# A change to a kernel

A Trainium2 kernel in raw Bass. Each change is traced through the code before it is run; then its result is given, and at the end why.

## The inputs

From the reference program:

~~~python
kernel_name = 'mk_gnn_ffn_d4_gnn_r32_4947c1'
~~~

The reference program's inputs, by name, type and shape:

~~~text
x: float32 [3125, 256]
src: int32 [50000]
dst: int32 [50000]
edge_weight: float32 [50000]
node_vec: float32 [3125]
L0_gnn_W: float32 [256, 256]
L0_ffn_gate_w: float32 [256, 8]
L0_ffn_gate_b: float32 [8]
L0_ffn_w1: float32 [8, 256, 1024]
L0_ffn_b1: float32 [8, 1024]
L0_ffn_w2: float32 [8, 1024, 256]
L0_ffn_b2: float32 [8, 256]
L1_gnn_W: float32 [3, 256, 256]
L1_gnn_b: float32 [3, 256]
L1_ffn_Wr: float32 [256, 8]
L1_ffn_W1s: float32 [256, 1024]
L1_ffn_b1s: float32 [1024]
L1_ffn_W2s: float32 [1024, 256]
L1_ffn_b2s: float32 [256]
L1_ffn_W1p: float32 [8, 256, 1024]
L1_ffn_b1p: float32 [8, 1024]
L1_ffn_W2p: float32 [8, 1024, 256]
L1_ffn_b2p: float32 [8, 256]
L2_gnn_W: float32 [256, 256]
L2_gnn_b: float32 [256]
L2_gnn_gamma: float32 [256]
L2_gnn_beta: float32 [256]
L2_ffn_router_w1: float32 [256, 128]
L2_ffn_router_b1: float32 [128]
L2_ffn_router_w2: float32 [128, 6]
L2_ffn_router_b2: float32 [6]
L2_ffn_expert_w1: float32 [6, 256, 256]
L2_ffn_expert_b1: float32 [6, 256]
L2_ffn_expert_w2: float32 [6, 256, 256]
L2_ffn_expert_b2: float32 [6, 256]
L2_ffn_expert_w3: float32 [6, 256, 256]
L2_ffn_expert_b3: float32 [6, 256]
L3_gnn_gat_w: float32 [256, 256]
L3_gnn_gat_a_src: float32 [4, 64]
L3_gnn_gat_a_tgt: float32 [4, 64]
L3_gnn_gat_b: float32 [256]
L3_gnn_ln_local_g: float32 [256]
L3_gnn_ln_local_b: float32 [256]
L3_gnn_ln_global_g: float32 [256]
L3_gnn_ln_global_b: float32 [256]
L3_gnn_ln2_g: float32 [256]
L3_gnn_ln2_b: float32 [256]
L3_gnn_in_proj_w: float32 [512, 256]
L3_gnn_conv_w: float32 [256, 4]
L3_gnn_conv_b: float32 [256]
L3_gnn_x_proj_w: float32 [48, 256]
L3_gnn_dt_proj_w: float32 [256, 16]
L3_gnn_dt_proj_b: float32 [256]
L3_gnn_A_log: float32 [256, 16]
L3_gnn_D_param: float32 [256]
L3_gnn_out_proj_w: float32 [256, 256]
L3_gnn_wl: float32 [256, 256]
L3_gnn_wg: float32 [256, 256]
L3_gnn_ff1_w: float32 [512, 256]
L3_gnn_ff1_b: float32 [512]
L3_gnn_ff2_w: float32 [256, 512]
L3_gnn_ff2_b: float32 [256]
L3_ffn_W1: float32 [256, 1024]
L3_ffn_b1: float32 [1024]
L3_ffn_Wg: float32 [1024, 8]
L3_ffn_bg: float32 [8]
L3_ffn_Wd: float32 [8, 1024, 256]
L3_ffn_bd: float32 [8, 256]
~~~

## The kernel

This version passes the check below. Parts that the changes do not touch are left out, as marked.

~~~python
from contextlib import ExitStack
import concourse.bass as bass
from concourse import mybir
ALU = mybir.AluOpType
ACT = mybir.ActivationFunctionType
F32 = mybir.dt.float32
BF16 = mybir.dt.bfloat16
I32 = mybir.dt.int32
U32 = mybir.dt.uint32
AX_X = mybir.AxisListType.X
RMAX = bass.bass_isa.ReduceOp.max
P = 128
N_NODES = 3125
D = 256
KD = D // P
NT = (N_NODES + P - 1) // P
NP = NT * P
LAST = N_NODES - (NT - 1) * P
G = 5
NG = NT // G
N_EDGES = 50000
EP, EC = 125, 400
SLOT_TILES = (N_EDGES + NT * (P - 1)) // P
RING = 16
HALF = RING // 2
ST = (SLOT_TILES + RING - 1) // RING * RING
SP_ = ST + RING
# ... lines 28 to 30 left out
MAX_BLOCKS = 48
HEADS, STATES, TAPS, RANK = 4, 16, 4, 16
CH = 400
NCH = NP // CH
TC = 640
NTC = NP // TC
STEP = RING // 2
STEPS = ST // STEP
ROW = D + HEADS
DEAD = NP - 1
PARTS = 3
ds, ts = bass.ds, bass.ts
# ... lines 43 to 45 left out
    def __init__(self, nc, name):
        self.nc, self.name, self.ctx, self.nums = nc, name, ExitStack(), []
        self.free = {kind: iter(numbers) for kind, numbers in SEMAPHORES.items()}
    def __enter__(self):
        return self
    def sem(self, name, kind="engine"):
        s = self.ctx.enter_context(self.nc.semaphore(f"{self.name}_{name}", next(self.free[kind])))
        self.nums.append(s.num)
        return s
    def sems(self, name, n, kind="engine"):
        return [self.sem(f"{name}{i}", kind) for i in range(n)]
    def row_dmas(self, n, each):
        return [RowDma(self.nc, j, each) for j in range(n)]
    def sb(self, name, shape, dt=F32):
        return self.ctx.enter_context(self.nc.sbuf_tensor(f"{self.name}_{name}", shape, dt))
    def ps(self, name, shape, dt=F32):
        return self.ctx.enter_context(self.nc.psum_tensor(f"{self.name}_{name}", shape, dt))
# ... lines 63 to 68 left out
class RowDma:
    values = {}
    def __init__(self, nc, j, each):
        self.sem = nc.row_dma[j]
        self.start = self.values.get(j, 0)
        self.values[j] = self.start + each
    def wait(self, eng, count):
        eng.wait_ge(self.sem, self.start + count)
class Chain:
    def __init__(self, eng, sem):
        self.eng, self.sem, self.n = eng, sem, 0
    def __call__(self, ins):
        self.n += 1
        ins.then_inc(self.sem, 1)
        self.eng.wait_ge(self.sem, self.n)
def load_constants(nc, k, x):
    with Phase(nc, "init") as ph:
        ld, dv, gp = ph.sems("ld", 2, "hardware"), ph.sem("dv"), ph.sem("gp")
# ... lines 87 to 90 left out
            def _(sp):
                sp.dma_start(k.x[:, 0:NT - 1, :], x[0:(NT - 1) * P, :].rearrange("(t p) d -> p t d", p=P)).then_inc(ld[0], 16)
                sp.wait_ge(dv, 1)
                sp.dma_start(k.x[0:LAST, NT - 1, :], x[(NT - 1) * P:N_NODES, :]).then_inc(ld[1], 16)
                sp.wait_ge(ld[0], 16)
                sp.wait_ge(ld[1], 16)
# ... lines 97 to 125 left out
GROUP = 5
def sort_edges(nc, k, src, dst, weight, by_src, by_dst, rec, xbuf, noise, vrow_dram, table, eps=1e-5):
    with Phase(nc, "es") as ph:
        ld, filled, back = ph.sems("ld", 3, "hardware"), ph.sem("filled", "hardware"), ph.sem("back", "hardware")
        cleared, stored = ph.sem("cleared", "hardware"), ph.sems("stored", G, "hardware")
        nld, vst, vld = ph.sem("nld", "hardware"), ph.sem("vst", "hardware"), ph.sem("vld", "hardware")
        placed, passed = [RowDma(nc, RING + h, 8 * EC) for h in range(2)], ph.sem("passed")
# ... lines 133 to 135 left out
        valued, vturned, rooted, root, rowed, measured, moved_on = (ph.sem(n) for n in ("valued", "vturned", "rooted", "root", "rowed", "stats", "onward"))
# ... lines 137 to 152 left out
        earlier, tied = ph.sb("earlier", [P, P]), ph.sb("tied", [P, P])
        below, upto, ties = (ph.sb(n, [P, NT]) for n in ("below", "upto", "ties"))
        st, stage = ph.sb("st", [P, NT, 6]), ph.sb("stage", [P, G, D])
        mean, var, dif, rstd = (ph.sb(n, [P, NT]) for n in ("mean", "var", "dif", "rstd"))
        pt, pown, ppos = ph.ps("pt", [P, 2, 512]), ph.ps("pown", [P, 512]), ph.ps("ppos", [P, 512])
        pdeg, pval, pturn = ph.ps("pdeg", [P, 2, 512]), ph.ps("pval", [P, 512]), ph.ps("pturn", [P, 512])
        vrow, less = k.t[:, 0, :], k.t[:, 1, :]
        groups = EC // GROUP
# ... lines 161 to 189 left out
            def _(g):
                g.wait_ge(filled, 16)
                g.wait_ge(slots, 1)
                for c in range(EC):
                    if c % HALF == 0 and c >= RING:
                        placed[c // HALF % 2].wait(g, 16 * HALF * (c // RING))
                        g.sem_inc(passed, 1)
                    g.indirect_dma_start(rec, bass.IndirectOffsetOnAxis(ap=tgt[:, c:c + 1], axis=0), recs[:, c, :], None).then_inc(placed[c // HALF % 2].sem, 16)
# ... lines 198 to 389 left out
def normalise(nc, name, k, scale=None, table=None, keep=False, dest=None, eps=1e-5, spill=None):
    with Phase(nc, name) as ph:
        dve, root, ready = ph.sem("dve"), ph.sem("root"), ph.sem("ready")
        tdone, evac, stored = ph.sems("tdone", G), ph.sems("evac", G), ph.sems("stored", G, "hardware")
        st = ph.sb("st", [P, NT, 6])
        mean, var, dif, rstd = (ph.sb(n, [P, NT]) for n in ("mean", "var", "dif", "rstd"))
        stage = ph.sb("stage", [P, G, D])
        pt = ph.ps("pt", [P, G, 512])
        spilled = ph.sem("spilled", "hardware")
# ... lines 399 to 432 left out
            def _(a):
                a.wait_ge(dve, NT + 7)
                a.activation(rstd[:, :], var[:, :], ACT.Sqrt).then_inc(root, 1)
                if dest is not None:
                    with a.Fori(0, NG) as i:
                        for j in range(G):
                            a.wait_ge(tdone[j], i + 1)
                            a.copy(dest[:, :, ds((i * G + j) * P, P)], pt[:, j, 0:D].rearrange("p (k n) -> p k n", k=KD)).then_inc(evac[j], 1)
# ... lines 441 to 452 left out
                def _(sp):
                    sp.dma_start(spill, k.x).then_inc(spilled, 16)
                    sp.wait_ge(spilled, 16)
            if table is not None:
                @b.sync
                def _(sp):
                    with sp.Fori(0, NG) as i:
                        for j in range(G):
                            sp.wait_ge(ready, i * G + j + 1)
                            sp.dma_start(table[ds((i * G + j) * P, P), 0:D], stage[:, j, :]).then_inc(stored[j], 16)
                    for s in stored:
                        sp.wait_ge(s, 16 * NG)
# ... lines 465 to 467 left out
def aggregate(nc, name, k, lists, table, acc, clear):
    gi, kl, wl, own = lists
    iters = ST // RING
    with Phase(nc, name) as ph:
        staged, landed, passed = ph.sem("staged"), ph.row_dmas(RING, 16 * iters), ph.sem("passed")
        oh_ready, summed, added = ph.sem("oh"), ph.sem("summed"), ph.sem("added")
        ix = ph.sb("ix", [P, RING], U32)
        rows, oh = ph.sb("rows", [P, RING, D]), ph.sb("oh", [P, RING, P])
        NB = 4
# ... lines 477 to 479 left out
            def _(g):
                with g.Fori(0, iters) as i:
                    for j in range(RING):
                        if j % HALF == 0:
                            g.wait_ge(staged, 2 * i + j // HALF + 1)
                            g.sem_inc(passed, 1)
                        g.indirect_dma_start(rows[:, j, :], None, table,
                                             bass.IndirectOffsetOnAxis(ap=ix[:, j:j + 1], axis=0)).then_inc(landed[j].sem, 16)
# ... lines 488 to 528 left out
def transform(nc, name, k, acc, w, mode, bias=None, table=None):
    with Phase(nc, name) as ph:
        ld, inn, mul, fin, passed = ph.sems("ld", 2, "hardware"), ph.sems("inn", G), ph.sems("mul", G), ph.sem("fin"), ph.sem("passed")
        free, ready = ph.sems("free", G), ph.sem("ready")
        tdone, evac, stored = ph.sems("tdone", G), ph.sem("evac"), ph.sems("stored", G, "hardware")
        wsb = ph.sb("w", [P, KD, D])
        ast = ph.sb("ast", [P, G, KD, P])
        tmp, out = ph.sb("tmp", [P, G, D]), ph.sb("out", [P, G, D])
        bb = ph.sb("bb", [P, D])
        pz = ph.ps("pz", [P, G, 512])
# ... lines 539 to 618 left out
BLOCK = 2 * P
# ... lines 620 to 624 left out
def logits(nc, name, k, hidden, w, bias, E, lg, act=None, w_in=None, b_in=None):
    C = NP // NG
    H = C // 2
    FT = hidden // P
    MB = min(4, 2 * FT)
    with Phase(nc, name) as ph:
        ld = ph.sem("ld", "hardware")
        mid, mid_act = ph.sem("mid"), ph.sem("mid_act")
        passed = ph.sem("passed")
        mul, evac, tr, put = ph.sem("mul"), ph.sem("evac"), ph.sem("tr"), ph.sem("put")
        wsb, bsb = ph.sb("w", [P, FT, E]), ph.sb("b", [E, 1])
        lst = ph.sb("lst", [E, C])
        pl, pt = ph.ps("pl", [P, 2, 512]), ph.ps("pt", [P, 512])
# ... lines 638 to 644 left out
            def _(sp):
                sp.dma_start(wsb[:, :, :], w.rearrange("(f p) e -> p f e", p=P)).then_inc(ld, 16)
                if bias is not None:
                    sp.dma_start(bsb[:, :], bias.rearrange("(e a) -> e a", a=1)).then_inc(ld, 16)
                if w_in is not None:
                    sp.dma_start(win[:, :, :], w_in.rearrange("(k p) f -> p k f", p=P)).then_inc(ld, 16)
                    sp.dma_start(bin_[:, :], b_in).then_inc(ld, 16)
# ... lines 652 to 693 left out
            def _(v):
                with v.Fori(0, NG) as i:
                    v.wait_ge(tr, i + 1)
                    v.tensor_copy(lg[:, ds(i * G, G), :], pt[:, 0:G * E].rearrange("p (t e) -> p t e", e=E)).then_inc(put, 1)
# ... lines 698 to 711 left out
class SharedExpert:
    HALF = G * P // 2
# ... lines 714 to 719 left out
        self.ph, self.py = ph.ps("sh_ph", [P, 2, 512]), ph.ps("sh_py", [P, 2, 512])
        self.ld, self.raised, self.bent, self.given, self.added, self.biased = (
            ph.sem("sh_ld", "hardware"), ph.sem("sh_raised"), ph.sem("sh_bent"), ph.sem("sh_given"), ph.sem("sh_added"), ph.sem("sh_biased"))
    def load(self, sp):
        w1, b1, w2, b2 = self.weights
        sp.dma_start(self.w1[:, :, :], w1.rearrange("(k p) f -> p k f", p=P)).then_inc(self.ld, 16)
        sp.dma_start(self.b1[:, :], b1).then_inc(self.ld, 16)
        sp.dma_start(self.w2[:, :, :], w2.rearrange("(f p) n -> p f n", p=P)).then_inc(self.ld, 16)
        sp.dma_start(self.b2[:, :], b2.partition_broadcast(P)).then_inc(self.ld, 16)
    def begin(self, pe):
        pe.wait_ge(self.ld, 64)
# ... lines 731 to 768 left out
def route(nc, name, k, lg, E, kind, xbuf, nblocks, share=None, size=BLOCK):
    C = {"capacity": 1, "top1": 1, "shared": 2, "soft2": 2}[kind]
    EE = E
# ... lines 772 to 779 left out
        before, tot, incl = (ph.sb(n, [P, N, EE]) for n in ("before", "tot", "incl"))
        nb_i, nb, endb, startb = ph.sb("nb_i", [P, EE], I32), ph.sb("nb", [P, EE]), ph.sb("endb", [P, EE]), ph.sb("startb", [P, EE])
# ... lines 782 to 894 left out
                def _(sp):
                    sh.load(sp)
            @b.gpsimd
            def _(g):
                g.wait_ge(ready, 1)
                for t in range(NT):
                    for q in range(C):
                        g.indirect_dma_start(xbuf, bass.IndirectOffsetOnAxis(ap=tgt_u[:, q * NT + t:q * NT + t + 1], axis=0),
                                             k.y[:, t, :], None).then_inc(placed.sem, 16)
                placed.wait(g, 16 * N)
def expert_blocks(nc, name, k, xbuf, ybuf, nblocks, hidden, last, size=BLOCK):
# ... lines 906 to 908 left out
    NB, NR = 4, size // P
# ... lines 910 to 915 left out
    with Phase(nc, name) as ph:
        loaded, once, xloaded = ph.sems("loaded", 2, "hardware"), ph.sem("once", "hardware"), ph.sems("xloaded", 2, "hardware")
        xt_done, xt_copied = ph.sems("xt_done", 2), ph.sems("xt_copied", 2)
        hmul, hact, ymul, ydone = ph.sem("hmul"), ph.sem("hact"), ph.sem("ymul"), ph.sem("ydone")
        stored, passed = ph.row_dmas(2, 16 * (nblocks // 2)), ph.sem("passed")
        xb, xt = ph.sb("xb", [P, 2, NR, D]), ph.sb("xt", [P, 2, KD, size])
        ws, bs = [], []
        for q, (w, _, _) in enumerate(hidden):
# ... lines 924 to 928 left out
        ys = ph.sb("ys", [P, 2, NR, D])
        pt, phid, py = ph.ps("pt", [P, 2, 512]), ph.ps("phid", [P, NB, 512]), ph.ps("py", [P, 2, 512])
        iters = nblocks // 2
        with nc.Block() as b:
# ... lines 933 to 993 left out
            def _(a):
# ... lines 995 to 1000 left out
                def block(i, s, more):
                    B = i * 2 + s
                    a.wait_ge(loaded[s], 16 * n_ld * i + 16 * n_ld)
                    for l, (kt, ft) in enumerate(dims):
                        sl = s if hidden[l][0].shape[0] > 1 else 0
                        for f in range(ft):
                            a.wait_ge(hmul, B * NF + offs[l] + f + 1)
                            a.activation(hs[l][:, f, :], phid[:, (offs[l] + f) % NB, 0:size], hidden[l][2],
                                         bias=bs[l][:, sl, f:f + 1]).then_inc(hact, 1)
# ... lines 1010 to 1018 left out
            def _(v):
                v.sem_inc(ydone, 2)
                with v.Fori(0, iters) as i:
                    for s in range(2):
                        stored[s].wait(v, 16 * i)
                        v.wait_ge(loaded[s], 16 * n_ld * i + 16 * n_ld)
                        for n in range(NR):
                            v.wait_ge(ymul, (i * 2 + s) * NR + n + 1)
                            v.tensor_tensor(ys[:, s, n, :], py[:, (s * NR + n) % 2, 0:D], bls[:, s, :], ALU.add).then_inc(ydone, 1)
            @b.gpsimd
            def _(g):
                with g.Fori(0, iters) as i:
                    for s in range(2):
                        B = i * 2 + s
                        g.wait_ge(ydone, B * NR + NR + 2)
                        g.sem_inc(passed, 1)
                        g.dma_start(ybuf[ds(B * size, size), :].rearrange("(n p) d -> p n d", p=P), ys[:, s, :, :]).then_inc(stored[s].sem, 16)
                for s in stored:
                    s.wait(g, 16 * iters)
def combine(nc, name, k, ybuf, C):
    with Phase(nc, name) as ph:
        staged, landed, added, passed = ph.sem("staged"), ph.row_dmas(G, 16 * C * NG), ph.sem("added"), ph.sem("passed")
        ix, rows = ph.sb("ix", [P, G], U32), ph.sb("rows", [P, G, D])
        with nc.Block() as b:
            @b.gpsimd
            def _(g):
                with g.Fori(0, C * NG) as i:
                    for j in range(G):
                        g.wait_ge(staged, i * G + j + 1)
                        g.sem_inc(passed, 1)
                        g.indirect_dma_start(rows[:, j, :], None, ybuf, bass.IndirectOffsetOnAxis(ap=ix[:, j:j + 1], axis=0)).then_inc(landed[j].sem, 16)
            @b.vector
            def _(v):
                for j in range(G):
                    v.tensor_copy(ix[:, j:j + 1], k.back[:, j:j + 1]).then_inc(staged, 1)
                for q in range(C):
                    with v.Fori(0, NG) as i:
                        for j in range(G):
                            xt = k.x[:, ds(i * G + j, 1), :].rearrange("p a d -> p (a d)")
                            n = q * NT + i * G + j
                            landed[j].wait(v, 16 * i + 16 * q * NG + 16)
                            v.wait_ge(added, n)
                            v.scalar_tensor_tensor(xt, rows[:, j, :], k.coef[:, ds(i * G + j + q * NT, 1)], xt, ALU.mult, ALU.add).then_inc(added, 1)
                            v.wait_ge(added, n + 1)
                            v.tensor_copy(ix[:, j:j + 1], k.back[:, ds(i * G + j + q * NT + G, 1)]).then_inc(staged, 1)
def degrees(nc, k):
    with Phase(nc, "deg") as ph:
        d, r = ph.sem("d"), ph.sem("r")
        with nc.Block() as b:
            @b.vector
            def _(v):
                v.tensor_scalar(k.dinv[:, :], k.deg_in[:, :], 1.0, None, ALU.add).then_inc(d, 1)
                v.wait_ge(r, 1)
                v.reciprocal(k.dinv[:, :], k.dinv[:, :]).then_inc(d, 1)
            @b.scalar
# ... lines 1074 to 1079 stand in the diff
        gm, bt, mean, var = (ph.sb(n, [P, D]) for n in ("gm", "bt", "mean", "var"))
        sq = ph.sb("sq", [P, G, D])
        tmp, zero, cleared = ph.sb("tmp", [P, G, D]), ph.sb("zero", [P, D]), ph.sem("cleared")
        pm = ph.ps("pm", [P, 2, 512])
        with nc.Block() as b:
            @b.sync
            def _(sp):
                sp.dma_start(gm[:, :], gamma.partition_broadcast(P)).then_inc(ld, 16)
                sp.dma_start(bt[:, :], beta.partition_broadcast(P)).then_inc(ld, 16)
            @b.tensor
            def _(pe):
                pe.matmul(pm[:, 0, 0:D], k.ones[:, :], k.y[:, 0, :], start=True, stop=False)
                with pe.Fori(0, NG - 1) as i:
# ... lines 1093 to 1109 left out
            def _(v):
                c = Chain(v, dve)
                v.memset(zero[:, :], 0.0).then_inc(cleared, 1)
                v.wait_ge(summed, 1)
                c(v.tensor_scalar(mean[:, :], pm[:, 0, 0:D], 1.0 / N_NODES, None, ALU.mult))
                with v.Fori(0, NG) as i:
                    for j in range(G):
                        yt = k.y[:, ds(i * G + j, 1), :].rearrange("p a d -> p (a d)")
                        v.tensor_tensor(yt, yt, mean[:, :], ALU.subtract).then_inc(centred, 1)
                v.wait_ge(summed, 1 + NT)
                c(v.tensor_scalar(var[:, :], pm[:, 1, 0:D], 1.0 / N_NODES, eps, ALU.mult, ALU.add))
                v.wait_ge(root, 1)
# ... lines 1122 to 1125 left out
                with v.Fori(0, NG) as i:
                    at = n + i * G * 3
                    v.wait_ge(dve, at)
                    for j in range(G):
                        v.tensor_tensor(tmp[:, j, :], k.y[:, ds(i * G + j, 1), :].rearrange("p a d -> p (a d)"), var[:, :], ALU.mult).then_inc(dve, 1)
# ... lines 1131 to 1146 left out
def affine_norm(nc, name, k, src, gain, bias, dest, add, eps=1e-5, refill=None):
    with Phase(nc, name) as ph:
        ld, dve, root = ph.sem("ld", "hardware"), ph.sem("dve"), ph.sem("root")
        filled = ph.sem("filled", "hardware")
        st = ph.sb("st", [P, NT, 6])
        mean, var, dif, rstd = (ph.sb(n, [P, NT]) for n in ("mean", "var", "dif", "rstd"))
        gb, bb, tmp = ph.sb("gb", [P, D]), ph.sb("bb", [P, D]), ph.sb("tmp", [P, G, D])
        with nc.Block() as b:
            @b.sync
            def _(sp):
                sp.dma_start(gb[:, :], gain.partition_broadcast(P)).then_inc(ld, 16)
                sp.dma_start(bb[:, :], bias.partition_broadcast(P)).then_inc(ld, 16)
                if refill is not None:
                    sp.dma_start(k.x, refill).then_inc(filled, 16)
                    sp.wait_ge(filled, 16)
            @b.vector
            def _(v):
# ... lines 1164 to 1180 left out
                with v.Fori(0, NG) as i:
                    rows = [dest[:, ds(i * G + j, 1), :].rearrange("p a d -> p (a d)") for j in range(G)]
# ... lines 1183 to 1198 left out
            def _(a):
                a.wait_ge(dve, NT + 7)
                a.activation(rstd[:, :], var[:, :], ACT.Sqrt).then_inc(root, 1)
def turn(nc, name, k, dest, rows=None, table=None):
    with Phase(nc, name) as ph:
        staged, tdone, evac = ph.sem("staged"), ph.sems("tdone", G), ph.sems("evac", G)
        landed = ph.sems("landed", G, "hardware")
        stage = ph.sb("stage", [P, G, D])
        pt = ph.ps("pt", [P, G, 512])
# ... lines 1208 to 1210 left out
                def _(sp):
                    with sp.Fori(0, NG) as i:
                        for j in range(G):
                            sp.wait_ge(tdone[j], i)
                            sp.dma_start(stage[:, j, :], table[ds((i * G + j) * P, P), :]).then_inc(landed[j], 16)
            else:
                @b.vector
                def _(v):
                    with v.Fori(0, NG) as i:
                        for j in range(G):
                            v.wait_ge(tdone[j], i)
                            v.tensor_copy(stage[:, j, :], rows[:, ds(i * G + j, 1), :].rearrange("p a d -> p (a d)")).then_inc(staged, 1)
# ... lines 1223 to 1235 left out
            def _(a):
                with a.Fori(0, NG) as i:
                    for j in range(G):
                        a.wait_ge(tdone[j], i + 1)
                        a.copy(dest[:, :, ds((i * G + j) * P, P)], pt[:, j, 0:D].rearrange("p (k n) -> p k n", k=KD)).then_inc(evac[j], 1)
def turn_back(nc, name, k, src, rows):
    with Phase(nc, name) as ph:
        staged, tdone, evac = ph.sem("staged"), ph.sems("tdone", G), ph.sems("evac", G)
        stage = ph.sb("stage", [P, G, KD, P])
        pt = ph.ps("pt", [P, G, 512])
        with nc.Block() as b:
            @b.scalar
            def _(a):
                with a.Fori(0, NG) as i:
                    for j in range(G):
                        a.wait_ge(tdone[j], i)
                        a.copy(stage[:, j, :, :], src[:, :, ds((i * G + j) * P, P)]).then_inc(staged, 1)
# ... lines 1253 to 1262 left out
            def _(v):
                with v.Fori(0, NG) as i:
                    for j in range(G):
                        v.wait_ge(tdone[j], i + 1)
                        v.tensor_copy(rows[:, ds(i * G + j, 1), :].rearrange("p a d -> p (a d)"), pt[:, j, 0:D]).then_inc(evac[j], 1)
def gate_rows(nc, k, zs, kept):
    with Phase(nc, "gz") as ph:
        landed, used, asked = ph.sems("landed", 2, "hardware"), ph.sem("used"), ph.sem("asked")
# ... lines 1271 to 1274 left out
            def _(a):
                with a.Fori(0, NCH // 2) as i:
                    for s in range(2):
                        a.wait_ge(landed[s], 16 * i + 16)
                        a.activation(z[:, s, :, :], z[:, s, :, :], ACT.Silu).then_inc(silu, 1)
# ... lines 1280 to 1290 left out
            def _(v):
                v.sem_inc(used, 2)
                with v.Fori(0, NCH // 2) as i:
                    for s in range(2):
                        v.wait_ge(silu, 2 * i + s + 1)
                        t = k.t[:, :, ds((2 * i + s) * CH, CH)]
                        v.tensor_tensor(t, t, z[:, s, :, :], ALU.mult).then_inc(used, 1)
def fetch_rows(nc, k, table):
    with Phase(nc, "fr") as ph:
        landed = ph.row_dmas(G, 16 * NG)
        staged, passed, added = ph.sem("staged"), ph.sem("passed"), ph.sem("added")
        ix, rows = ph.sb("ix", [P, G], U32), ph.sb("rows", [P, G, D])
        with nc.Block() as b:
            @b.gpsimd
            def _(g):
                with g.Fori(0, NG) as i:
                    for j in range(G):
                        g.wait_ge(staged, i * G + j + 1)
                        g.sem_inc(passed, 1)
                        g.indirect_dma_start(rows[:, j, :], None, table, bass.IndirectOffsetOnAxis(ap=ix[:, j:j + 1], axis=0)).then_inc(landed[j].sem, 16)
# ... lines 1311 to 1322 left out
        ld, dve, act = ph.sem("ld", "hardware"), ph.sem("dve"), ph.sem("act")
        bb, inv, low = ph.sb("bb", [P, D]), ph.sb("inv", [P, NT, HEADS]), ph.sb("low", [P, NT, D])
# ... lines 1325 to 1330 left out
            def _(sp):
                sp.dma_start(bb[:, :], bias.partition_broadcast(P)).then_inc(ld, 16)
# ... lines 1333 to 1362 left out
            def _(pe):
                pe.wait_ge(risen, 1)
                pe.matmul(pb[:, 0:NT], k.ones[0:1, :], gap[:, :], start=True, stop=True).then_inc(told, 1)
            @b.scalar
            def _(a):
                a.wait_ge(begun, 7)
                a.activation(gap[:, :], gap[:, :], ACT.Exp).then_inc(powered, 1)
                a.wait_ge(dve, 5 + HEADS)
                a.activation(low[:, :, :], low[:, :, :], ACT.Exp).then_inc(act, 1)
def gate_and_feed(nc, k, t2, wl, wg, w1, b1, w2, b2):
    KH = 2 * KD
    with Phase(nc, "gf") as ph:
        ld = ph.sem("ld", "hardware")
# ... lines 1376 to 1379 left out
        gate, dif, hid = ph.sb("gate", [P, KD, CH]), ph.sb("dif", [P, KD, CH]), ph.sb("hid", [P, KH, CH])
# ... lines 1381 to 1383 left out
            def _(sp):
                for dst, w in ((wls, wl), (wgs, wg), (w1s, w1), (w2s, w2)):
                    sp.dma_start(dst[:, :, :], w.rearrange("(k p) n -> p k n", p=P)).then_inc(ld, 16)
                sp.dma_start(b1s[:, :], b1).then_inc(ld, 16)
                sp.dma_start(b2s[:, :], b2).then_inc(ld, 16)
# ... lines 1389 to 1467 left out
        self.k, self.table, self.kl_rows, self.ag = k, table, kl_rows, ag
        self.gi, self.kl, _, self.own = lists
        self.landed = ph.row_dmas(2, 16 * STEP * (STEPS // 2))
# ... lines 1471 to 1473 left out
        self.weighed, self.summed, self.added, self.chain, self.passed, self.asked, self.went = (ph.sem("at_" + n) for n in ("weighed", "summed", "added", "chain", "passed", "asked", "went"))
        self.ix = ph.sb("at_ix", [P, 2, STEP], U32)
        self.rows, self.oh = ph.sb("at_rows", [P, RING, ROW]), ph.sb("at_oh", [P, RING, P])
# ... lines 1477 to 1533 left out
    def add(self, v, d, h, tiles, which=range(STEP)):
# ... lines 1535 to 1567 left out
        tiles = load_tiles(pe, self.pe_registers, self.own, s * STEP)
# ... lines 1569 to 1608 left out
def project_heads(nc, k, w, heads, lists, table, xs, kl_rows):
    W = D + 2 * HEADS
    kl = lists[1]
    with Phase(nc, "tg") as ph:
        ld, mul, ready, done, passed = ph.sem("ld", "hardware"), ph.sem("mul"), ph.sem("ready"), ph.sem("done"), ph.sem("passed")
        stored, spilled, dve, turned, cast = ph.sems("stored", G, "hardware"), ph.sem("spilled", "hardware"), ph.sem("dve"), ph.sem("turned"), ph.sem("cast")
        placed = ph.row_dmas(1, 16 * NT)[0]
        wsb, head, prod = ph.sb("w", [P, KD, W]), ph.sb("head", [P, 2, D]), ph.sb("prod", [P, KD, 2, D])
        out, dead, klt = ph.sb("out", [P, G, ROW]), ph.sb("dead", [P, 1]), ph.sb("klt", [P, 4, P], BF16)
        pz, pk = ph.ps("pz", [P, G, 512]), ph.ps("pk", [P, 4, P])
# ... lines 1619 to 1635 left out
            def _(g):
                for t in range(NT):
                    g.indirect_dma_start(xs, bass.IndirectOffsetOnAxis(ap=k.rank[:, t:t + 1], axis=0), k.y[:, t, :], None).then_inc(placed.sem, 16)
                placed.wait(g, 16 * NT)
# ... lines 1640 to 1680 left out
def mamba_and_attention(nc, k, w, lists, kl_rows, drams):
    xs, zs, bc, table, y_kept = drams
# ... lines 1683 to 1687 left out
    with Phase(nc, "mx") as ph:
# ... lines 1689 to 1691 left out
        stage = work[:, 0:G * D].rearrange("p (j d) -> p j d", j=G)
# ... lines 1693 to 1715 left out
        with nc.Block() as b:
# ... lines 1717 to 1771 left out
            def _(g):
                ga.gather(g)
# ... lines 1774 to 1857 left out
            def _(a):
# ... lines 1859 to 1912 left out
                def keep(pair, state, s):
# ... lines 1914 to 1930 left out
            def _(v):
# ... lines 1932 to 1989 left out
                def multiply(pair, c, s):
                    for o in range(KD):
                        v.wait_ge(b_landed[s], 16 * pair + 16)
                        v.wait_ge(summed, (pair * 2 + s) * KD + o + 1)
                        v.tensor_tensor(dbx[:, s, o, :], xc[:, o, ds(c * TC, TC)], bb[:, s, :], ALU.mult).then_inc(multiplied, 1)
                def scan(pair, state, s):
                    for o in range(KD):
# ... lines 1997 to 2000 left out
                        v.tensor_tensor_scan(da[:, s, o, :], da[:, s, o, :], dbx[:, s, o, :], last[:, o, ds(state, 1)], ALU.mult, ALU.add).then_inc(scanned, 1)
# ... lines 2002 to 2006 left out
                with v.Fori(0, NTC) as t:
                    with v.Fori(0, STATES // 4) as n:
                        for p in range(2):
# ... lines 2010 to 2013 left out
                            multiply(pair, t, 0)
                            scan(pair, n * 4 + p * 2, 0)
                            outputs(pair, 0)
                            tiles = ga.tiles(v, *before)
                            ga.add(v, *before, tiles, FIRST)
                            multiply(pair, t, 1)
                            scan(pair, n * 4 + p * 2 + 1, 1)
                            ga.add(v, *before, tiles, REST)
                            ga.scores(v, d + N0, p)
                            outputs(pair, 1)
                            ga.rise(v, d + N0, p)
                            ga.pick(v, d + N0, p)
                    v.wait_ge(closed, 2 * KD * t + 2 * KD)
                    for o in range(KD):
                        y = k.t[:, o, ds(t * TC, TC)].rearrange("p (a n) -> p a n", a=2)
# ... lines 2029 to 2035 stand in the diff
    with ExitStack() as ctx:
# ... lines 2037 to 2043 stand in the diff
        transform(nc, "tm", k, k.t, w("out_proj_w"), "rows", table=ys)
        k.x, k.y = k.y, k.x
        k.rows = sb("rows", [P, NT, D])
        local_rows(nc, k, by_dst, w("gat_b"))
        affine_norm(nc, "nl", k, k.rows, w("ln_local_g"), w("ln_local_b"), k.rows, False, refill=x_kept)
        turn(nc, "tl", k, k.t, rows=k.rows)
        fetch_rows(nc, k, ys)
        affine_norm(nc, "ng", k, k.rows, w("ln_global_g"), w("ln_global_b"), k.rows, False)
        with nc.sbuf_tensor("t2", [P, KD, NP], F32) as t2:
            turn(nc, "tt", k, t2, rows=k.rows)
            gate_and_feed(nc, k, t2, w("wl"), w("wg"), w("ff1_w"), w("ff1_b"), w("ff2_w"), w("ff2_b"))
        turn_back(nc, "tb", k, k.t, k.y)
        affine_norm(nc, "n2g", k, k.y, w("ln2_g"), w("ln2_b"), k.x, True)
class Keep:
    pass
def program(nc, a, out):
    k = Keep()
    with ExitStack() as ctx:
        def sb(name, shape, dt=F32):
            return ctx.enter_context(nc.sbuf_tensor(name, shape, dt))
# ... lines 2064 to 2070 left out
        k.ident, k.before, k.ones, k.onesmask = (sb(n, [P, P]) for n in ("ident", "before", "ones", "onesmask"))
        k.iota, k.onerow = sb("iota", [P, SP_]), sb("onerow", [P, EC])
        k.pnum, k.pnum_i, k.lastmask = sb("pnum", [P, 1]), sb("pnum_i", [P, 1], I32), sb("lastmask", [P, 1])
        k.dinv, k.deg_in, k.deg_out = sb("dinv", [P, NT]), sb("deg_in", [P, NT]), sb("deg_out", [P, NT])
        by_src = (sb("s_gi", [P, SP_], U32), sb("s_kl", [P, SP_]), sb("s_wl", [P, SP_]), sb("s_own", [1, SP_], I32))
        by_dst = (sb("d_gi", [P, SP_], U32), sb("d_kl", [P, SP_]), None, sb("d_own", [1, SP_], I32))
        k.lg, k.expert, k.small = sb("lg", [P, NT, 8]), sb("expert", [P, NT, 9]), sb("small", [P, NT])
        k.coef, k.back = sb("coef", [P, 3 * NT]), sb("back", [P, 3 * NT + G], U32)
        k.block_expert = sb("block_expert", [1, MAX_BLOCKS], I32)
        xbuf, ybuf = dram("xbuf", (MAX_BLOCKS * BLOCK + 3 * NP, D)), dram("ybuf", (MAX_BLOCKS * BLOCK, D))
        RowDma.values.clear()
        nc.row_dma = [ctx.enter_context(nc.semaphore(f"row_dma{j}", n)) for j, n in enumerate(ROW_DMAS)]
        table = dram("table", (NP, D))
        rec = dram("rec", (P * ST, REC), I32)
        xs, ys, heads = dram("xs", (NP, D)), dram("ys", (NP, D)), dram("heads", (NP, ROW))
        x_kept, y_kept, kl_rows = dram("x_kept", (P, NT, D)), dram("y_kept", (P, NT, D)), dram("kl_rows", (SP_ * P,), BF16)
        zs, bc, vrow = dram("zs", (P, KD, NP)), dram("bc", (2 * STATES, NP)), dram("vrow", (NP,))
        def edges(v):
            return v.rearrange("(p c) -> p c", c=EC)
# ... lines 2090 to 2113 stand in the diff
        normalise(nc, "n5", k, keep=True, dest=k.t)
        logits(nc, "g5", k, P, a["L2_ffn_router_w2"], a["L2_ffn_router_b2"], 6, k.lg[:, :, 0:6], ACT.Relu, a["L2_ffn_router_w1"], a["L2_ffn_router_b1"])
        nb = block_count(2 * N_NODES, 6)
# ... lines 2117 to 2124 stand in the diff
        route(nc, "r7", k, k.lg[:, :, 0:8], 8, "top1", xbuf, nb, size=P)
        expert_blocks(nc, "e7", k, xbuf, ybuf, nb, [(a["L3_ffn_W1"].unsqueeze(0), a["L3_ffn_b1"].unsqueeze(0), ACT.Gelu)], (a["L3_ffn_Wd"], a["L3_ffn_bd"]), size=P)
        combine(nc, "c7", k, ybuf[0:nb * P, :], 1)
        store(nc, k, out)
def store(nc, k, out):
    with Phase(nc, "out") as ph:
        done = ph.sems("done", 2, "hardware")
        with nc.Block() as b:
            @b.sync
            def _(sp):
                sp.dma_start(out[0:(NT - 1) * P, :].rearrange("(t p) d -> p t d", p=P), k.x[:, 0:NT - 1, :]).then_inc(done[0], 16)
                sp.dma_start(out[(NT - 1) * P:N_NODES, :], k.x[0:LAST, NT - 1, :]).then_inc(done[1], 16)
                sp.wait_ge(done[0], 16)
                sp.wait_ge(done[1], 16)
# ... lines 2139 to 2176 left out
~~~

## The check

Each version is built for the chip and then run in the instruction-level simulator with its race detector on. The run must end, and the outputs must be finite and agree with the reference within bounds. A version can fail by a data race, a semaphore race, a deadlock, NaN or inf, wrong values, a read of memory that it has not written, or a refusal by the build. The simulator fills memory that was never written with NaN and refuses most reads of bytes that still belong to an earlier tile.

## Change 1, to the kernel above

~~~diff
--- before.py
+++ after.py
@@ -1074,6 +1074,202 @@
             def _(a):
                 a.wait_ge(d, 1)
                 a.activation(k.dinv[:, :], k.dinv[:, :], ACT.Sqrt).then_inc(r, 1)
+class Transformed:
+    BUFS = 3
+    def __init__(self, acc, w, bias=None):
+        self.acc, self.w, self.bias = acc, w, bias
+    def begin(self, nc, k, ph):
+        self.k = k
+        self.ld, self.mul, self.freed, self.added = ph.sem("ld", "hardware"), ph.sem("mul"), ph.sem("freed"), ph.sem("added")
+        self.wsb, self.bb, self.tmp = ph.sb("w", [P, KD, D]), ph.sb("bb", [P, D]), ph.sb("tmp", [P, G, D])
+        self.pz = ph.ps("pz", [P, self.BUFS, 512])
+        self.loads = 16 * (1 + (self.bias is not None))
+    def load(self, sp):
+        sp.dma_start(self.wsb[:, :, :], self.w.rearrange("(k p) n -> p k n", p=P)).then_inc(self.ld, 16)
+        if self.bias is not None:
+            sp.dma_start(self.bb[:, :], self.bias.partition_broadcast(P)).then_inc(self.ld, 16)
+    def multiply(self, pe, t):
+        if t == 0:
+            pe.wait_ge(self.ld, self.loads)
+        if t >= self.BUFS:
+            pe.wait_ge(self.freed, t - self.BUFS + 1)
+        for q in range(KD):
+            mm = pe.matmul(self.pz[:, t % self.BUFS, 0:D], self.acc[:, q, ts(t, P)], self.wsb[:, q, :], start=q == 0, stop=q == KD - 1)
+        mm.then_inc(self.mul, 1)
+    def update(self, v, tiles):
+        x, k = self.k.x, self.k
+        if self.bias is None:
+            for t in tiles:
+                v.wait_ge(self.mul, t + 1)
+                v.tensor_tensor(x[:, t, :], x[:, t, :], self.pz[:, t % self.BUFS, 0:D], ALU.add).then_inc(self.added, 1)
+                v.sem_inc(self.freed, 1)
+            return
+        if tiles[0] == 0:
+            v.wait_ge(self.ld, self.loads)
+        else:
+            v.wait_ge(self.added, tiles[0])
+        for t in tiles:
+            v.wait_ge(self.mul, t + 1)
+            v.scalar_tensor_tensor(self.tmp[:, t % G, :], self.pz[:, t % self.BUFS, 0:D], k.dinv[:, t:t + 1], self.bb[:, :],
+                                   ALU.mult, ALU.add).then_inc(self.freed, 1)
+        for t in tiles:
+            v.wait_ge(self.freed, t + 1)
+            v.scalar_tensor_tensor(x[:, t, :], self.tmp[:, t % G, :], 0.0, x[:, t, :], ALU.max, ALU.add).then_inc(self.added, 1)
+class Gathered:
+    RING = 16
+    def __init__(self, ybuf, choices):
+        self.ybuf, self.choices = ybuf, choices
+    def begin(self, nc, k, ph):
+        self.k = k
+        self.landed = [RowDma(nc, n, 16 * self.choices * len(range(n, NT, self.RING))) for n in range(self.RING)]
+        self.once, self.added, self.passed = ph.sem("once"), ph.sem("added"), ph.sem("passed")
+        self.rows = ph.sb("rows", [P, self.RING, self.choices, D])
+    def fetch(self, g):
+        back = self.k.back
+        for t in range(NT):
+            if t >= self.RING:
+                g.wait_ge(self.added, t - self.RING + 1)
+                g.sem_inc(self.passed, 1)
+            for q in range(self.choices):
+                g.indirect_dma_start(self.rows[:, t % self.RING, q, :], None, self.ybuf,
+                                     bass.IndirectOffsetOnAxis(ap=back[:, q * NT + t:q * NT + t + 1], axis=0)).then_inc(self.landed[t % self.RING].sem, 16)
+    def update(self, v, tiles):
+        x, coef = self.k.x, self.k.coef
+        for q in range(self.choices):
+            last = q == self.choices - 1
+            for t in tiles:
+                if q == 0:
+                    self.landed[t % self.RING].wait(v, 16 * self.choices * (t // self.RING + 1))
+                else:
+                    v.wait_ge(self.once, t + 1)
+                v.scalar_tensor_tensor(x[:, t, :], self.rows[:, t % self.RING, q, :], coef[:, q * NT + t:q * NT + t + 1], x[:, t, :],
+                                       ALU.mult, ALU.add).then_inc(self.added if last else self.once, 1)
+def refresh(nc, name, k, source, scale=None, table=None, keep=False, dest=None, gate=None, spill=None, eps=1e-5):
+    TB, SLOTS = 3, 2 * G
+    with Phase(nc, name) as ph:
+        source.begin(nc, k, ph)
+        dve, measured, varied, root, scaled = ph.sem("dve"), ph.sem("measured"), ph.sem("varied"), ph.sem("root"), ph.sem("scaled")
+        tdone, evac, judged = ph.sem("tdone"), ph.sem("evac"), ph.sem("judged")
+        st = ph.sb("st", [P, NT, 6])
+        mean, var, dif, rstd = (ph.sb(n, [P, NT]) for n in ("mean", "var", "dif", "rstd"))
+        if not keep:
+            stage = ph.sb("stage", [P, SLOTS, D])
+        if table is not None:
+            stored = ph.sems("stored", SLOTS, "hardware")
+        if spill is not None:
+            spilled = ph.sem("spilled", "hardware")
+        if dest is not None:
+            pt = ph.ps("pt", [P, TB, 512])
+        if gate is not None:
+            gw, gb, E, lg = gate
+            gld = ph.sem("gld", "hardware")
+            gws, gbs = ph.sb("gw", [P, KD, E]), ph.sb("gb", [P, E])
+            pl = ph.ps("pl", [P, 512])
+        groups = [range(g * G, (g + 1) * G) for g in range(NG)]
+        def scaled_row(t):
+            return k.y[:, t, :] if keep else stage[:, t % SLOTS, :]
+        with nc.Block() as b:
+            if isinstance(source, Transformed) or gate is not None or table is not None or spill is not None:
+                @b.sync
+                def _(sp):
+                    if isinstance(source, Transformed):
+                        source.load(sp)
+                    if gate is not None:
+                        sp.dma_start(gws[:, :, :], gw.rearrange("(k p) e -> p k e", p=P)).then_inc(gld, 16)
+                        if gb is not None:
+                            sp.dma_start(gbs[:, :], gb.partition_broadcast(P)).then_inc(gld, 16)
+                    if table is not None:
+                        for t in range(NT):
+                            sp.wait_ge(scaled, t + 1)
+                            sp.dma_start(table[ts(t, P), 0:D], scaled_row(t)).then_inc(stored[t % SLOTS], 16)
+                    if spill is not None:
+                        sp.wait_ge(source.added, NT)
+                        sp.dma_start(spill, k.x).then_inc(spilled, 16)
+                        sp.wait_ge(spilled, 16)
+                    if table is not None:
+                        for n, s in enumerate(stored):
+                            sp.wait_ge(s, 16 * len(range(n, NT, SLOTS)))
+            if isinstance(source, Gathered):
+                @b.gpsimd
+                def _(g):
+                    source.fetch(g)
+            @b.vector
+            def _(v):
+                c = Chain(v, dve)
+                def scale_rows(g):
+                    tiles = groups[g]
+                    s = slice(tiles[0], tiles[-1] + 1)
+                    v.wait_ge(root, g + 1)
+                    c(v.reciprocal(rstd[:, s], rstd[:, s]))
+                    if scale is not None:
+                        c(v.tensor_tensor(rstd[:, s], rstd[:, s], scale[:, s], ALU.mult))
+                    for t in tiles:
+                        if not keep and t >= SLOTS:
+                            if dest is not None:
+                                v.wait_ge(tdone, t - SLOTS + 1)
+                            if table is not None:
+                                v.wait_ge(stored[t % SLOTS], 16 * (t // SLOTS))
+                        v.tensor_scalar(scaled_row(t), k.x[:, t, :], mean[:, t:t + 1], rstd[:, t:t + 1], ALU.subtract, ALU.mult).then_inc(scaled, 1)
+                for g, tiles in enumerate(groups):
+                    s = slice(tiles[0], tiles[-1] + 1)
+                    source.update(v, tiles)
+                    for t in tiles:
+                        v.wait_ge(source.added, t + 1)
+                        v.bn_stats(st[:, t, :], k.x[:, t, :]).then_inc(measured, 1)
+                    v.wait_ge(measured, tiles[-1] + 1)
+                    c(v.tensor_tensor(mean[:, s], st[:, s, 1], st[:, s, 4], ALU.add))
+                    c(v.tensor_scalar(mean[:, s], mean[:, s], 0.5, None, ALU.mult))
+                    c(v.tensor_tensor(dif[:, s], st[:, s, 1], st[:, s, 4], ALU.subtract))
+                    c(v.tensor_tensor(dif[:, s], dif[:, s], dif[:, s], ALU.mult))
+                    c(v.tensor_scalar(dif[:, s], dif[:, s], 0.25, eps, ALU.mult, ALU.add))
+                    c(v.tensor_tensor(var[:, s], st[:, s, 2], st[:, s, 5], ALU.add))
+                    c(v.scalar_tensor_tensor(var[:, s], var[:, s], 1.0 / D, dif[:, s], ALU.mult, ALU.add))
+                    v.sem_inc(varied, 1)
+                    if g:
+                        scale_rows(g - 1)
+                scale_rows(NG - 1)
+                if gate is not None:
+                    v.wait_ge(judged, NT)
+                    logits_ = pl[:, 0:NT * E].rearrange("p (t e) -> p t e", e=E)
+                    if gb is not None:
+                        v.wait_ge(gld, 32)
+                        v.tensor_tensor(lg, logits_, gbs[:, :].unsqueeze(1).broadcast_to([P, NT, E]), ALU.add)
+                    else:
+                        v.tensor_copy(lg, logits_)
+            @b.scalar
+            def _(a):
+                for g in range(NG + 1):
+                    if g < NG:
+                        s = slice(groups[g][0], groups[g][-1] + 1)
+                        a.wait_ge(varied, g + 1)
+                        a.activation(rstd[:, s], var[:, s], ACT.Sqrt).then_inc(root, 1)
+                    if g and dest is not None:
+                        for t in groups[g - 1]:
+                            a.wait_ge(tdone, t + 1)
+                            a.copy(dest[:, :, ts(t, P)], pt[:, t % TB, 0:D].rearrange("p (k n) -> p k n", k=KD)).then_inc(evac, 1)
+            if dest is not None:
+                @b.tensor
+                def _(pe):
+                    for g in range(NG + 2):
+                        if g < NG and isinstance(source, Transformed):
+                            for t in groups[g]:
+                                source.multiply(pe, t)
+                        if 0 < g <= NG:
+                            for t in groups[g - 1]:
+                                pe.wait_ge(scaled, t + 1)
+                                if t >= TB:
+                                    pe.wait_ge(evac, t - TB + 1)
+                                for q in range(KD):
+                                    mm = pe.transpose(pt[:, t % TB, q * P:(q + 1) * P], scaled_row(t)[:, q * P:(q + 1) * P], k.ident[:, :])
+                                mm.then_inc(tdone, 1)
+                        if g > 1 and gate is not None:
+                            if g == 2:
+                                pe.wait_ge(gld, 32 if gb is not None else 16)
+                            for t in groups[g - 2]:
+                                pe.wait_ge(evac, t + 1)
+                                for q in range(KD):
+                                    mm = pe.matmul(pl[:, t * E:(t + 1) * E], dest[:, q, ts(t, P)], gws[:, q, :], start=q == 0, stop=q == KD - 1)
+                                mm.then_inc(judged, 1)
 def batch_norm(nc, k, gamma, beta, eps=1e-5):
     with Phase(nc, "bn") as ph:
         ld, dve, summed, centred, squared, root = ph.sem("ld", "hardware"), ph.sem("dve"), ph.sem("summed"), ph.sem("centred"), ph.sem("squared"), ph.sem("root")
@@ -2029,7 +2225,7 @@
                         v.tensor_tensor(y, y, pmm[:, 2 * o:2 * o + 2, 0:H2], ALU.add).then_inc(flushed, 1)
                 end = (STEPS // 2 - 1, 1)
                 ga.add(v, *end, ga.tiles(v, *end))
-def attention_layer(nc, k, a, by_dst, drams):
+def attention_layer(nc, k, a, by_dst, source, drams):
     xs, ys, zs, bc, table, kl_rows, x_kept, y_kept = drams
     def w(name):
         return a["L3_gnn_" + name]
@@ -2037,7 +2233,7 @@
         def sb(name, shape, dt=F32):
             return ctx.enter_context(nc.sbuf_tensor(name, shape, dt))
         k.score, k.hist = sb("score", [P, NT, HEADS]), sb("hist", [P, STEPS + 1])
-        normalise(nc, "n6", k, keep=True, dest=k.t, spill=x_kept)
+        refresh(nc, "c5", k, source, keep=True, dest=k.t, spill=x_kept)
         project_heads(nc, k, w("gat_w"), (w("gat_a_src"), w("gat_a_tgt")), by_dst, table, xs, kl_rows)
         mamba_and_attention(nc, k, w, by_dst, kl_rows, (xs, zs, bc, table, y_kept))
         gate_rows(nc, k, zs, y_kept)
@@ -2090,24 +2286,20 @@
         load_constants(nc, k, a["x"])
         sort_edges(nc, k, edges(a["src"]), edges(a["dst"]), edges(a["edge_weight"]), by_src, by_dst, rec, xbuf[0:MAX_BLOCKS * BLOCK, :], a["node_vec"], vrow, table)
         aggregate(nc, "a0", k, by_src, table, k.t, True)
-        transform(nc, "t0", k, k.t, a["L0_gnn_WT"], "add")
-        normalise(nc, "n1", k, keep=True, dest=k.t)
-        logits(nc, "g1", k, D, a["L0_ffn_gate_w"], a["L0_ffn_gate_b"], 8, k.lg[:, :, 0:8])
+        refresh(nc, "t0", k, Transformed(k.t, a["L0_gnn_WT"]), keep=True, dest=k.t, gate=(a["L0_ffn_gate_w"], a["L0_ffn_gate_b"], 8, k.lg[:, :, 0:8]))
         route(nc, "r1", k, k.lg[:, :, 0:8], 8, "capacity", xbuf, 16)
         expert_blocks(nc, "e1", k, xbuf, ybuf, 16, [(a["L0_ffn_w1"], a["L0_ffn_b1"], ACT.Relu)], (a["L0_ffn_w2"], a["L0_ffn_b2"]))
-        combine(nc, "c1", k, ybuf[0:16 * BLOCK, :], 1)
         degrees(nc, k)
-        normalise(nc, "n2", k, scale=k.dinv, table=table, dest=k.t)
+        refresh(nc, "c1", k, Gathered(ybuf[0:16 * BLOCK, :], 1), scale=k.dinv, table=table, dest=k.t)
         for l in range(3):
             aggregate(nc, f"a2{l}", k, by_dst, table, k.t, False)
-            transform(nc, f"t2{l}", k, k.t, a["L1_gnn_W"][l], "next" if l < 2 else "last", a["L1_gnn_b"][l], table)
-        normalise(nc, "n3", k, keep=True, dest=k.t)
-        logits(nc, "g3", k, D, a["L1_ffn_Wr"], None, 8, k.lg[:, :, 0:8])
+            if l < 2:
+                transform(nc, f"t2{l}", k, k.t, a["L1_gnn_W"][l], "next", a["L1_gnn_b"][l], table)
+        refresh(nc, "t22", k, Transformed(k.t, a["L1_gnn_W"][2], a["L1_gnn_b"][2]), keep=True, dest=k.t, gate=(a["L1_ffn_Wr"], None, 8, k.lg[:, :, 0:8]))
         nb = block_count(2 * N_NODES, 8)
         route(nc, "r3", k, k.lg[:, :, 0:8], 8, "shared", xbuf, nb, share=[a["L1_ffn_" + n][8] for n in ("W1", "b1", "W2", "b2")])
         expert_blocks(nc, "e3", k, xbuf, ybuf, nb, [(a["L1_ffn_W1"], a["L1_ffn_b1"], ACT.Gelu)], (a["L1_ffn_W2"], a["L1_ffn_b2"]))
-        combine(nc, "c3", k, ybuf[0:nb * BLOCK, :], 2)
-        normalise(nc, "n4", k, scale=k.dinv, table=table, dest=k.t)
+        refresh(nc, "c3", k, Gathered(ybuf[0:nb * BLOCK, :], 2), scale=k.dinv, table=table, dest=k.t)
         aggregate(nc, "a4", k, by_dst, table, k.t, False)
         transform(nc, "t4", k, k.t, a["L2_gnn_WT"], "keep", a["L2_gnn_b"])
         batch_norm(nc, k, a["L2_gnn_gamma"], a["L2_gnn_beta"])
@@ -2117,8 +2309,8 @@
         route(nc, "r5", k, k.lg[:, :, 0:6], 6, "soft2", xbuf, nb)
         expert_blocks(nc, "e5", k, xbuf, ybuf, nb, [(a["L2_ffn_expert_w1"], a["L2_ffn_expert_b1"], ACT.Relu), (a["L2_ffn_expert_w2"], a["L2_ffn_expert_b2"], ACT.Relu)],
                       (a["L2_ffn_expert_w3"], a["L2_ffn_expert_b3"]))
-        combine(nc, "c5", k, ybuf[0:nb * BLOCK, :], 2)
-        attention_layer(nc, k, a, by_dst, (xs, ys, zs, bc, heads, kl_rows, x_kept, y_kept))
+        last = Gathered(ybuf[0:nb * BLOCK, :], 2)
+        attention_layer(nc, k, a, by_dst, last, (xs, ys, zs, bc, heads, kl_rows, x_kept, y_kept))
         normalise(nc, "n7", k, keep=True, dest=k.t)
         logits(nc, "g7", k, 1024, a["L3_ffn_Wg"], a["L3_ffn_bg"], 8, k.lg[:, :, 0:8], ACT.Gelu, a["L3_ffn_W1"], a["L3_ffn_b1"])
         nb = block_count(N_NODES, 8, P)
~~~

### Trace

1. The diff, hunk by hunk.
 - `Transformed` is new. It uses `ld, mul, freed, added`, SBUF `w, bb, tmp`, and PSUM `pz` of 3 banks.
 - `Gathered` is new. It uses `landed` (16 `RowDma`), `once, added, passed`, and `rows [P,16,choices,256]`.
 - `refresh` is new. It uses `dve, measured, varied, root, scaled, tdone, evac, judged`, up to 10 `stored`, `spilled`, `gld`, `stage` of 10 slots, `pt` of 3 banks and `pl` of 1 bank.
 - `attention_layer` gains `source` and calls `refresh("c5")` in place of `normalise("n6")`.
 - `program` replaces t0/n1/g1, c1/n2, t22/n3/g3, c3/n4 and c5/n6 by `refresh` calls, and `degrees` moves before c1.

2. Space and semaphores. PSUM in t0 and t22 is 3+3+1 = 7 banks of 8. `Gathered` with two choices adds 32 KiB of rows. `k.x`, `k.y` and `k.t` take 25,600 bytes each, so c3 with 10 KiB of stage stays far under 208 KiB. Hardware semaphores in c1 are 10; in t0 they are `ld` and `gld`. `sort_edges` draws 3+1+1+1+5+3 = 14 from that kind, so the pool is large enough. `nc.row_dma` indices 0..15 exist, since `aggregate` uses 16.

3. `Gathered` counts. For n = 0..8, `range(n, 25, 16)` has 2 members; for 9..15 it has 1. With two choices slot 0 totals 64. Tile 0 waits for start+32 and tile 16 for start+64. Can tile 16's DMA fill tile 0's count? It is issued after `wait_ge(added, 1)`, and `added` follows tile 0's landed wait, so no. The wait always asks for the full sum of both DMAs on the semaphore, which matches the Trainium skill's DMA page on shared semaphores.

4. `Gathered.update`, two choices. The q = 0 update of tile t increments `once`; the q = 1 update waits `once >= t+1`, then increments `added`. The read-modify-write of `x[:, t, :]` is ordered, and so is reuse of both row halves. With one choice `added` is the only count and covers the one read. Offsets come straight from `k.back`, which was filled before this phase; columns reach q*25+24 = 49, inside 3*NT+G = 80.

5. Statistics. `bn_stats` waits `added >= t+1`; the group then waits `measured`. Each small op goes through `Chain`, which waits on `dve`. `v.sem_inc(varied, 1)` comes after the last chained wait, so `var` is complete when ScalarE sees `varied`. The mean and variance algebra is right: half the sum of means, M2 sum over D, plus a quarter of the squared difference with eps. This one closes.

6. Deadlock. PE step g = 1 runs multiplies 5..9 before transposes 0..4. DVE's g = 1 update needs only `mul` up to 10, then posts `varied` 2, then scales group 0. ScalarE at g = 1 takes `varied` 2, then evacuates group 0, letting transpose 3 pass `evac >= 1`. At g = 3 the same pattern holds: PE needs `freed` from DVE's group 3 update, DVE needs `mul`, and ScalarE evacuates group 2 after `varied` 4. Final group: `scale_rows(4)` waits `root` 5, which ScalarE issues after evacuating group 2. In c1 its `tdone` slot waits are 11..15, satisfied by group 2's transposes. No cycle appears.

7. `k.t` is both `acc` and `dest` in t0 and t22. Can the copy to `dest[:, :, ts(t, P)]` overwrite columns still to be multiplied? Copy t follows `tdone` t+1, then `scaled` t+1, `added` t+1, and `mul` t+1, so multiply t has read those columns. Other tiles use other columns. The gate matmul waits `evac >= t+1`. Ordered.

8. Stage and table. Tile 10 reuses slot 0 after `tdone >= 1` and `stored[0] >= 16`; tile 20 waits 32. Final totals are 48 for slots 0..4 and 32 for the rest. One DMA per semaphore is in flight. These close.

9. Gate. `pl` columns t*8..t*8+7 make 200 fp32, one bank. Each group's `start` clears the bank's bits, but the previous group is already finished and its data stays, as the Trainium skill's PSUM page states. DVE reads after `judged >= 25`. `gld` waits are 32 with a bias and 16 without. This matches the loads.

10. `pz` reuse with bias (t22). `scalar_tensor_tensor(...).then_inc(self.freed, 1)` reads `pz`, so `freed` is a completion signal. `multiply` for t = 3 waits `freed >= 1`, then writes bank 0. Ordered. `tmp` is rewritten only after `added >= tiles[0]`, which covers all former reads.

11. `pz` reuse without bias (t0). The lines are `v.tensor_tensor(x[:, t, :], x[:, t, :], self.pz[:, t % self.BUFS, 0:D], ALU.add).then_inc(self.added, 1)` and next `v.sem_inc(self.freed, 1)`. Is there a wait between them? None is printed: the next wait is `mul` of the following tile, and `added` is waited on only after the whole group's updates. The Trainium skill's PSUM page says that a sequencer-only increment waits for earlier instructions to be dispatched, not completed.
 Trip t = 0: DVE passes `mul >= 1`, dispatches the add reading bank 0 of `pz`, and `freed` can become 1 at once. PE at t = 3 waits `freed >= 1` and starts a matmul into bank 0. Nothing makes PE wait on `added` 1. PE has multiplies 1 and 2 before it, but those order nothing against the DVE read.
 Middle trip t = 4: `freed >= 2` comes likewise from an unfinished add of tile 1 in bank 1. Last trip t = 24 waits `freed` 22, from tile 21. Group boundaries add waits on `added` by DVE, yet within a group the reuse distance is 3 and is uncovered for t = 3 and 4.

12. Could queue order save it? DVE is FIFO, but the increment is not attached to the add, in contrast with step 5's `varied`, where the chain wait comes first. The path from the DVE read of `pz` bank 0 to the PE write has no completion edge. That is a read against a write of the same bytes and bank, which nothing orders.

13. Remaining places. The spill waits `added >= 25` and `k.x` is not written later in the phase. `degrees` touches only `dinv` and `deg_in`, and c1 reads `dinv` afterwards. The bodies of the old `transform` modes are left out, so only the printed formulas can be judged; relu(pz*dinv + b) + x is finite and plausible.

14. Weighing. Counts, space and progress all close. The fault met first is in t0, the first `refresh`: `freed` is raised by a bare `sem_inc` while the add may still read `pz`. The race detector should report the matmul for tile 3 against the add of tile 0. What remains uncertain is whether the detector treats that increment as following the add's completion.

Verdict before the run: it fails with a data race (chance of passing: 27 in 100).

### Result

The version failed with a data race.

~~~text
PsumBankConflict: PSUM bank conflict (core 0): PE WRITE(t0_pz) and the earlier DVE READ(t0_pz) both use PSUM bank 0, partitions 0-31, and nothing orders them: the earlier instruction is DVE instruction #2237 and engine PE is only synchronized with DVE instructions through #2236.
Prior Instruction I-3308 : DVE TensorTensor wait:S[t0_mul]>=1 out=[dt.float32@x_sb_set:[[6406, 128], [1, 256]]] in=[dt.float32@x_sb_set:[[6406, 128], [1, 256]], dt.float32@t0_pz_set:[[1536, 128], [1, 256]]] op=AluOpType.add  update:S[t0_added]++1
Current Instruction I-3627 :  PE Matmult wait:S[t0_freed]>=1 out=[dt.float32@t0_pz_set:[[1536, 128], [1, 256]]] in=[dt.float32@t0_w_set:[[512, 128], [1, 256]], dt.float32@t_sb_set+384:[[6400, 128], [1, 128]]] start_tensor_calc=True stop_tensor_calc=False tile_size=(128, 128) tile_position=(0, 0) 
~~~

## Trying a fix

Step 11 found it: I-3308, DVE #2237, is the tile 0 add reading `t0_pz`; I-3627 waits `t0_freed>=1`, which orders PE only through #2236. The repair must gate bank reuse on the add's completion, already counted by `added`.

~~~diff
--- before.py
+++ after.py
@@ -1093,5 +1093,5 @@
             pe.wait_ge(self.ld, self.loads)
         if t >= self.BUFS:
-            pe.wait_ge(self.freed, t - self.BUFS + 1)
+            pe.wait_ge(self.added if self.bias is None else self.freed, t - self.BUFS + 1)
         for q in range(KD):
             mm = pe.matmul(self.pz[:, t % self.BUFS, 0:D], self.acc[:, q, ts(t, P)], self.wsb[:, q, :], start=q == 0, stop=q == KD - 1)
@@ -1103,5 +1103,4 @@
                 v.wait_ge(self.mul, t + 1)
                 v.tensor_tensor(x[:, t, :], x[:, t, :], self.pz[:, t % self.BUFS, 0:D], ALU.add).then_inc(self.added, 1)
-                v.sem_inc(self.freed, 1)
             return
         if tiles[0] == 0:
~~~

Without a bias, the multiply of tile t now waits for `added` at t - 2, raised on completion by the add of tile t - 3, the bank's last reader. That add needs only an earlier multiply, so no cycle arises; the biased path keeps `freed`. `varied` already follows a chained wait. No space is added. The remaining risk is a later fault in t22, c1, c3 or c5, hidden because the run stopped in t0. Chance of passing: 85 in 100.

The patched version passed the check.

The run confirms that the pair is ordered and that no later phase fails; the patched version was not run on a chip. The patch cures the fault, asks for no order beyond the needed one, and gives up nothing, though `freed` stays allocated and unused in t0. The forecast's "That add needs only an earlier multiply" is false: from group 2 on, the DVE queue puts `scale_rows` and its wait on `root` before the adds. No cycle follows.

## Why change 1 failed

The deciding rule is on the Trainium skill's PSUM page: an increment is a completion signal when it is attached to the engine instruction, and a sequencer-only one with no wait or drain before it is not. Before the change, t0 ran `transform` with five `pz` banks and its own `free` semaphores, which likely guarded reuse; those lines are left out. A chip is exposed too: the same page gives `PSUM_COLLISION` and wrong read data when the two accesses overlap.

The trace in hindsight. Steps 11 and 12 decided it, and step 14 named the exact pair.

Step 11 is false in its extent: "uncovered for t = 3 and 4". Tiles 5 to 9 are uncovered as well, then 13, 14, 18, 19, 23 and 24. Tiles 10 to 12, and likewise 15 to 17 and 20 to 22, are covered by the `scaled` waits of the preceding transposes. The patched version covers all of them.

Step 2 is false on "`k.x`, `k.y` and `k.t` take 25,600 bytes each" for `k.x` and `k.y`: the message gives `x_sb` a row of 6406 fp32, 25,624 bytes, and `y_sb` has a row of 6500 fp32, 26,000 bytes.

Step 14's doubt, whether the checker treats the bare increment as completion, is settled: it does not. Step 13 leaves the old `transform` modes unjudged, as their lines are left out.

To carry over. When a change adds a buffer-release semaphore, check that its increment is attached to the last reading instruction or to a later compute instruction of the same engine, or follows a wait on that read's completion or a drain of that engine, or that another wait already orders the reuse after the read; a bare `sem_inc` after the read does not by itself make the buffer safe to reuse.
